# A change to a kernel

A Trainium2 kernel in raw Bass. Each change is traced through the code before it is run; then its result is given, and at the end why.

## The inputs

The reference program's inputs, by name, type and shape:

~~~text
x: float32 [4, 512, 512]
ctx_512: float32 [4, 512, 128]
L0_xattn_q_norm_w: float32 [512]
L0_xattn_k_norm_w: float32 [128]
L0_xattn_w_out: float32 [512, 512]
L0_ffn_W_router: float32 [512, 8]
L0_ffn_W_gate: float32 [512, 1376]
L0_ffn_W_up: float32 [512, 1376]
L0_ffn_W_down: float32 [1376, 512]
L0_ffn_sA_gate: float32 [512, 8]
L0_ffn_sB_gate: float32 [8, 1376]
L0_ffn_sA_up: float32 [512, 8]
L0_ffn_sB_up: float32 [8, 1376]
L0_ffn_sA_down: float32 [1376, 8]
L0_ffn_sB_down: float32 [8, 512]
L0_ffn_A_gate: float32 [8, 512, 8]
L0_ffn_B_gate: float32 [8, 8, 1376]
L0_ffn_A_up: float32 [8, 512, 8]
L0_ffn_B_up: float32 [8, 8, 1376]
L0_ffn_A_down: float32 [8, 1376, 8]
L0_ffn_B_down: float32 [8, 8, 512]
L0_ffn_expert_bias: float32 [8]
L1_xattn_W_k: float32 [128, 128]
L1_xattn_b_k: float32 [128]
L1_xattn_ln_gamma: float32 [512]
L1_xattn_ln_beta: float32 [512]
L1_ffn_router_w: float32 [64, 512]
L1_ffn_w_gate: float32 [64, 512, 192]
L1_ffn_w_up: float32 [64, 512, 192]
L1_ffn_w_down: float32 [64, 192, 512]
~~~

## The kernel

This version passes the check below. Parts that the changes do not touch are left out, as marked.

~~~python
import concourse.bass as bass
from concourse import mybir
F32 = mybir.dt.float32
F32R = mybir.dt.float32r
BF16 = mybir.dt.bfloat16
U32 = mybir.dt.uint32
ALU = mybir.AluOpType
ACT = mybir.ActivationFunctionType
AX = mybir.AxisListType.X
P = 128
B, T, C = 4, 512, 512
NT = T // P
KC = C // P
H, G = 16, 4
HPG = H // G
HD = C // H
CKV = G * HD
ROT = HD // 2
E0, R0 = 8, 8
LR = R0 * (E0 + 1)
DFF = 1376
NF = -(-DFF // P)
PJ = E0 + 2 * LR
WG, WU, WD = 0, P, KC * 2 * P
WBG, WBU, WAD = WD + C, WD + C + P, WD + C + 2 * P
WCOLS = WAD + LR
E1, K1, F1, CAP = 64, 8, 192, 128
FH = F1 // 2
NTOK = B * T
ROWS = NTOK + P
HROW = C + E1
EPS_LN, EPS_RMS, EPS_SIM = 1e-5, 1e-5, 1e-6
class Chain:
    def __init__(self, engine, sem, per, base=0):
        self.engine, self.sem, self.per, self.base, self.n = engine, sem, per, base, 0
    def __call__(self, instruction):
        self.n += 1
        instruction.then_inc(self.sem, 1)
        self.engine.wait_ge(self.sem, self.base + self.n)
    def end(self):
        assert self.n == self.per, (self.sem, self.n, self.per)
def build(nc, x, ctx_in, w, out, hx):
    place = {"at": 16896}
    def sb(name, shape, dt=F32):
        size = 1
        for s in shape[1:]:
            size *= s
        size = -(-size * mybir.dt.size(dt) // 32) * 32
        t = nc.alloc_sbuf_tensor_at(name, shape, dt, offset=place["at"])
        place["at"] += size
        assert place["at"] <= 229344, (name, place["at"])
        return t
    def sem(name):
        return nc.alloc_semaphore(name)
    PS = nc.alloc_psum_tensor("PS", [P, 8 * 512], F32)
    def bank(i, a=0, b=512, parts=P):
        return PS[0:parts, i * 512 + a:i * 512 + b]
    ident = sb("ident", [P, P])
    identb = sb("identb", [P, P], BF16)
    mask_qk = sb("mask_qk", [P, P], BF16)
    mask_kq = sb("mask_kq", [P, P], BF16)
    zrow = sb("zrow", [1, 512], BF16)
# ... lines 63 to 69 stand in the diff
    blockmask = sb("blockmask", [P, NT, P])
    sel = sb("sel", [P, HPG, P], F32R)
    cosw = sb("cosw", [P, NT, C])
    sinw = sb("sinw", [P, NT, C])
# ... lines 74 to 127 left out
    WRAW = [sb(f"WRAW{s}", [P, WCOLS]) for s in range(2)]
    WHI = [sb(f"WHI{s}", [P, WCOLS], F32R) for s in range(2)]
    WLO = [sb(f"WLO{s}", [P, WCOLS], F32R) for s in range(2)]
    SIL = sb("SIL", [P, T])
    HID = sb("HID", [P, T])
# ... lines 133 to 136 left out
    LXH = sb("LXH", [LR, 2, T], F32R)
# ... lines 138 to 171 left out
        return ap.rearrange("(a n) -> a n", a=1).broadcast_to([P, n])
    names = ("x_loaded ctx_loaded end_sp end_pool end_act end_dve end_pe alone_dve alone_pool alone_pe alone_sp "
             "qab_ready q_ready k_pre norm_in norm_out ctxT_ps ctxT_sb kv_ps kv_act kv_dve "
             "stack_ready stack_T stack_sb_a stack_sb_d v_ready s_ps s_max nm_ready mt_ps rm_ready "
# ... lines 176 to 186 stand in the diff
    scattered = sem("scattered")
    setup_loaded, setup_dve, setup_act, dummy_rows = (sem(n) for n in (
        "setup_loaded", "setup_dve", "setup_act", "dummy_rows"))
    n_loads = [0]
    with nc.Block() as block:
        @block.sync
        def _(sp):
            loads = [(ident, w["ident"]), (identb, w["identb"]), (mask_qk, w["mask_qk"]),
                     (mask_kq, w["mask_kq"]), (iota8, w["iota8"]), (dummy, w["dummy"]),
                     (revt, w["revt"]), (blockmask, w["blockmask"]), (sel_raw, w["sel"]),
                     (cq, w["cos_q"]), (sq, w["sin_q"]), (ck, w["cos_k"]), (sk, w["sin_k"]),
                     (wo_raw, w["wo"]), (ac_raw, w["acat"]), (bd_raw, w["bdown"]),
                     (wk, w["wk"]), (rw, w["rw"])]
            for dst, src in loads:
                n = len(src.shape)
                sp.dma_start(dst[(slice(None),) * n], src).then_inc(setup_loaded, 16)
            sp.dma_start(bk_col[:, :], w["bk"].rearrange("(p a) -> p a", a=1)).then_inc(setup_loaded, 16)
            for dst, src, n in ((bk_row, w["bk"], CKV), (gam, w["gamma"], T), (bet, w["beta"], T),
                                (ebias, w["ebias"], E0), (wq_bc, w["wq"], C), (wkn_bc, w["wkn"], CKV)):
                sp.dma_start(dst[:, :], bcast(src, n)).then_inc(setup_loaded, 16)
            n_loads[0] = len(loads) + 7
            sp.wait_ge(setup_dve, 3)
            sp.dma_start(hx[NTOK:ROWS, :], ZR[:, :]).then_inc(dummy_rows, 16)
            sp.dma_start(out[NTOK:ROWS, :], ZR[:, 0:C]).then_inc(dummy_rows, 16)
            sp.wait_ge(dummy_rows, 32)
        @block.vector
        def _(dve):
            step = Chain(dve, setup_dve, None)
# ... lines 215 to 220 stand in the diff
                                                     (cosk, sink, wkn_bc, ck, sk, G)):
                    def heads(ap, a, b):
                        return ap.rearrange("p (h d) -> p h d", h=nh)[:, :, a:b]
                    def table(ap, a, b):
                        return ap[:, t, a:b].unsqueeze(1).broadcast_to([P, nh, b - a])
                    step(dve.tensor_tensor(heads(tab_c[:, t, :], 0, HD), heads(wt[:, :], 0, HD),
                                           table(c_, 0, HD), ALU.mult))
                    step(dve.tensor_tensor(heads(tab_s[:, t, :], 0, ROT), heads(wt[:, :], ROT, HD),
                                           table(s_, 0, ROT), ALU.mult))
                    step(dve.tensor_tensor(heads(tab_s[:, t, :], ROT, HD), heads(wt[:, :], 0, ROT),
                                           table(s_, ROT, HD), ALU.mult))
            dve.wait_ge(setup_act, 4)
            step(dve.tensor_tensor(woL[:, :, :], wo_raw[:, :, :], woH[:, :, :], ALU.subtract))
            step(dve.tensor_tensor(acL[:, :, :], ac_raw[:, :, :], acH[:, :, :], ALU.subtract))
            step(dve.tensor_tensor(bdL[:, :], bd_raw[:, :], bdH[:, :], ALU.subtract))
        @block.gpsimd
        def _(pool):
            for name in S:
                if name not in BY_DMA:
                    pool.sem_inc(S[name], 1)
            for name in M:
                pool.sem_inc(M[name], 1)
        @block.scalar
        def _(act):
            act.wait_ge(setup_loaded, 16 * n_loads[0])
            for dst, src in ((woH, wo_raw), (acH, ac_raw), (sel, sel_raw)):
                act.activation(dst[:, :, :], src[:, :, :], ACT.Copy).then_inc(setup_act, 1)
            act.activation(bdH[:, :], bd_raw[:, :], ACT.Copy).then_inc(setup_act, 1)
    DVE_B, POOL_B, ACT_B, DVE_G, POOL_G = KSTEPS["dve"], KSTEPS["pool"], KSTEPS["act"], KSTEPS["g_dve"], KSTEPS["g_pool"]
    def batch_start(engine, b):
        for name in ("end_sp", "end_pool", "end_act", "end_dve", "end_pe"):
# ... lines 252 to 257 stand in the diff
            with sp.Fori(0, B) as b:
                batch_start(sp, b)
                alone(sp, "sp")
                sp.dma_start(CTX[:, :, :], rows(ctx_in[bass.ds(b * T, T), :], NT)).then_inc(S["ctx_loaded"], 16)
# ... lines 262 to 269 stand in the diff
                sp.dma_start(WRAW[1][:, :], w["ffn"][P:2 * P, :]).then_inc(w_loaded[1], 16)
                with sp.Fori(1, NF // 2) as i:
                    load_w(2 * i, 0)
                    load_w(2 * i + 1, 1)
                load_w(NF - 1, 0)
                sp.wait_ge(S["key_ready"], 1 + b + 1)
                alone(sp, "sp")
                sp.dma_start(rows(hx[bass.ds(b * T, T), :], NT), HN[:, :, :]).then_inc(S["hx_stored"], 16)
                sp.dma_start(rows(out[bass.ds(b * T, T), :], NT), X[:, :, :]).then_inc(S["out_stored"], 16)
                sp.wait_ge(S["hx_stored"], 16 * (b + 1))
                sp.wait_ge(S["out_stored"], 16 * (b + 1))
                sp.sem_inc(S["end_sp"], 1)
        @block.gpsimd
        def _(pool):
            step = Chain(pool, S["pool_step"], POOL_B)
            with pool.Fori(0, B) as b:
# ... lines 286 to 292 left out
                for t in range(NT):
                    pool.wait_ge(S["qab_ready"], 1 + NT * b + t + 1)
                    pool.tensor_tensor(QR[:, t, :], QA[:, t, :], QB[:, t, :], ALU.add).then_inc(S["q_ready"], 1)
# ... lines 296 to 299 left out
                with pool.Fori(0, G) as g:
# ... lines 301 to 308 left out
                    pool.tensor_tensor(ks[:, :, :, 1, :], kin, ks[:, :, :, 0, :], ALU.subtract).then_inc(S["stack_ready"], 1)
                    for n in range(HPG):
# ... lines 311 to 314 left out
                        pool.tensor_tensor(qs[:, :, 1, :, :], qin, qs[:, :, 0, :, :], ALU.subtract).then_inc(S["stack_ready"], 1)
# ... lines 316 to 319 left out
                    pool.tensor_copy(V5[:, :, 0:HD], CTX[:, :, bass.ds(g * HD, HD)]).then_inc(S["v_ready"], 1)
# ... lines 321 to 323 left out
                def hidden(f, slot):
                    pool.wait_ge(S["hid_ready"], 1 + b * NF + f + 1)
                    pool.wait_ge(S["dn_ps"], 1 + b * NF + f - 1)
                    hid_split(slot)
                def hid_split(slot):
                    alone(pool, "pool")
                    pool.tensor_copy(HH[slot][:, :], HID[:, :]).then_inc(S["hh_ready"], 1)
                def hidden_tail(f, slot):
                    pool.wait_ge(S["hh_ready"], 1 + b * NF + f + 1)
                    pool.tensor_tensor(HL[slot][:, :], HID[:, :], HH[slot][:, :], ALU.subtract).then_inc(S["hl_ready"], 1)
                pool.wait_ge(S["hid_ready"], 1 + b * NF + 1)
                pool.wait_ge(S["dn_ps"], 1 + b * NF)
# ... lines 336 to 348 left out
        def _(act):
            with act.Fori(0, B) as b:
                batch_start(act, b)
                act.wait_ge(S["ctxT_ps"], 1 + b + 1)
                act.activation(XN[:, 0, :], bank(0), ACT.Copy).then_inc(S["ctxT_sb"], 1)
                act.wait_ge(S["kv_ps"], 1 + b + 1)
                act.activation(KVT[:, :], bank(1), ACT.Identity, bias=bk_col[:, 0:1]).then_inc(S["kv_act"], 1)
                with act.Fori(0, G) as g:
                    gi = b * G + g
                    for i, (item, dst) in enumerate(((0, KST), (1, QST[0]), (3, QST[2]))):
                        act.wait_ge(S["stack_T"], 1 + 5 * gi + item + 1)
                        act.activation(dst[:, :], bank(item), ACT.Copy).then_inc(S["stack_sb_a"], 1)
                    for j in range(NT):
                        act.wait_ge(S["st_ps"], 1 + NT * gi + j + 1)
                        n = (NT - j) * P
                        if j == 0:
                            src = PS[:, 4 * 512:8 * 512].rearrange("p (n q) -> p n q", n=HPG)
                        elif j == 1:
                            src = PS[:, 0:4 * 512].rearrange("p (n q) -> p n q", n=HPG)[:, :, 0:n]
                        elif j == 2:
                            src = PS[:, 4 * 512:6 * 512].rearrange("p (n q) -> p n q", n=HPG)
                        else:
                            src = bank(6).rearrange("p (n q) -> p n q", n=HPG)
                        act.activation(PTj(j), src, ACT.Exp).then_inc(S["pt_ready"], 1)
                for t in range(NT):
                    act.wait_ge(S["oT_ps"], 1 + NT * b + t + 1)
                    act.activation(OTH[:, :, t * P:(t + 1) * P], bank(t).rearrange("p (k q) -> p k q", k=KC),
                                   ACT.Copy).then_inc(S["oT_hi"], 1)
                act.wait_ge(S["op_ps"], 1 + NT * (b + 1))
                for t in range(NT):
                    act.wait_ge(S["xT_ps"], 1 + NT * b + t + 1)
                    act.activation(XTH[:, :, t * P:(t + 1) * P], bank(t).rearrange("p (k q) -> p k q", k=KC),
# ... lines 381 to 409 stand in the diff
                    act.wait_ge(S["xT3_ps"], 1 + NT * b + t + 1)
                    act.activation(XTF[:, :, t * P:(t + 1) * P], bank(t).rearrange("p (k q) -> p k q", k=KC),
                                   ACT.Copy).then_inc(S["xT3_sb"], 1)
                act.wait_ge(S["o1_ps"], 1 + b + 1)
                act.activation(OT1[:, :], bank(4), ACT.Copy, scale=float(C) ** -0.5).then_inc(S["o1_sb"], 1)
# ... lines 415 to 418 left out
                for t in range(NT):
                    act.wait_ge(S["xT4_ps"], 1 + NT * b + t + 1)
                    act.activation(XTF[:, :, t * P:(t + 1) * P], bank(4 + t).rearrange("p (k q) -> p k q", k=KC),
                                   ACT.Copy).then_inc(S["xT4_sb"], 1)
# ... lines 423 to 427 left out
        def _(dve):
            step = Chain(dve, S["dve_step"], DVE_B)
            gstep = Chain(dve, S["g_dve"], DVE_G)
            with dve.Fori(0, B) as b:
                step.base, step.n = b * DVE_B, 0
                batch_start(dve, b)
                def sig(instruction, name, value):
                    instruction.then_inc(S[name], 1)
                    dve.wait_ge(S[name], 1 + value)
# ... lines 437 to 452 left out
                dve.wait_ge(S["ctx_loaded"], 16 * (b + 1))
# ... lines 454 to 459 left out
                dve.wait_ge(S["x_loaded"], 16 * (b + 1))
# ... lines 461 to 491 left out
                with dve.Fori(0, G) as g:
# ... lines 493 to 497 left out
                    for i, (t, lo) in enumerate(((3, 0), (2, 4), (1, 0), (0, 2))):
                        dve.wait_ge(S["s_ps"], 1 + NT * gi + i + 1)
                        n = (t + 1) * P
                        if t >= 2:
                            src = PS[:, lo * 512:(lo + 4) * 512].rearrange("p (n k) -> p n k", n=HPG)[:, :, 0:n]
                        else:
                            src = PS[:, lo * 512:lo * 512 + HPG * n].rearrange("p (n k) -> p n k", n=HPG)
# ... lines 505 to 576 left out
                for t in range(NT):
                    ins = dve.tensor_tensor(LG[:, t, :, :], PA[:, t, E0:PJ].rearrange("p (h r) -> p h r", h=2),
                                            WX[:, t, :].unsqueeze(1).broadcast_to([P, 2, LR]), ALU.mult)
                    if t < NT - 1:
# ... lines 581 to 610 stand in the diff
                dve.wait_ge(S["ld_hi"], 1 + b + 1)
                sig(dve.tensor_tensor(LDL[:, :], bank(3, parts=LR), LDH[:, :], ALU.subtract), "ld_lo", b + 1)
                for t in range(NT):
                    dve.wait_ge(S["ffn_ps"], 1 + NT * b + t + 1)
                    sig(dve.tensor_tensor(X[:, t, :], bank(4 + t), X[:, t, :], ALU.add), "x2_ready", NT * b + t + 1)
# ... lines 616 to 653 left out
                step(dve.tensor_tensor(SR[:, :, :], MK[:, :, :], SC[:, :, :], ALU.mult))
                step(dve.tensor_reduce(sm[2][:, :], SR[:, :, :], AX, ALU.add))
                step(dve.tensor_scalar(sm[3][:, :], sm[2][:, :], 1e-20, None, ALU.add))
                step(dve.reciprocal(sm[2][:, :], sm[3][:, :]))
# ... lines 658 to 664 stand in the diff
        @block.tensor
        def _(pe):
            def three(dst, a, b_, first, last, **kw):
                pe.matmul(dst, a[0], b_[0], start=first, stop=False, **kw)
                pe.matmul(dst, a[0], b_[1], start=False, stop=False, **kw)
                return pe.matmul(dst, a[1], b_[0], start=False, stop=last, **kw)
            with pe.Fori(0, B) as b:
                batch_start(pe, b)
                pe.wait_ge(S["ctx_loaded"], 16 * (b + 1))
# ... lines 674 to 686 left out
                with pe.Fori(0, G) as g:
# ... lines 688 to 723 left out
                    pe.transpose(bank(3, 0, P), NM2[:, :], ident[:, :]).then_inc(S["mt_ps"], 1)
# ... lines 725 to 764 left out
                for t in range(NT):
# ... lines 766 to 768 left out
                        mm = three(bank(4 + t // 2, (t % 2) * 256, (t % 2) * 256 + PJ),
                                   (XTH[:, k, sl], XTL[:, k, sl]), (acH[:, k, :], acL[:, k, :]), k == 0, k == KC - 1)
                    if t % 2:
# ... lines 772 to 778 stand in the diff
                            c0 = k * 2 * P + h * P
                            three(bank(bk), (hi[:, c0:c0 + P], lo[:, c0:c0 + P]), (XTH[:, k, :], XTL[:, k, :]),
                                  k == 0, False)
                        c0 = WBG + h * P
                        three(bank(bk), (hi[0:LR, c0:c0 + P], lo[0:LR, c0:c0 + P]), (LXH[:, h, :], LXL[:, h, :]),
# ... lines 784 to 789 stand in the diff
                        three(bank(2, t * LR, (t + 1) * LR), (HH[slot][:, sl], HL[slot][:, sl]),
                              (hi[:, WAD:WAD + LR], lo[:, WAD:WAD + LR]), False, False, skip_group_check=True)
                        mm = three(bank(4 + t), (HH[slot][:, sl], HL[slot][:, sl]),
                                   (hi[:, WD:WD + C], lo[:, WD:WD + C]), False, False, skip_group_check=True)
                    mm.then_inc(S["dn_ps"], 1)
                pe.wait_ge(S["lg_ready"], 1 + b + 1)
                for h in range(2):
                    for t in range(NT):
                        mm = pe.transpose(bank(6 + h, t * P, (t + 1) * P, parts=LR), LG[:, t, h, :], ident[:, :])
                    mm.then_inc(S["lx_ps"], 1)
# ... lines 800 to 804 left out
                alone(pe, "pe")
                with pe.Fori(0, NF // 2) as i:
                    for d in (1, 2):
                        gate_up(2 * i + d, d % 2)
# ... lines 809 to 814 stand in the diff
                    mm = three(bank(2, t * LR, (t + 1) * LR), (HH[slot][:, sl], HL[slot][:, sl]),
                               (hi[:, WAD:WAD + LR], lo[:, WAD:WAD + LR]), False, True, skip_group_check=True)
                mm.then_inc(S["ha_ps"], 1)
# ... lines 818 to 821 left out
                mm.then_inc(S["dn_ps"], 1)
# ... lines 823 to 856 left out
                alone(pe, "pe")
                for t in range(NT):
                    mm = pe.transpose(bank(1, t * P, (t + 1) * P, parts=E1), MK[:, t, :], ident[:, :])
                mm.then_inc(S["mk_ps"], 1)
# ... lines 861 to 913 stand in the diff
            def load(e, s):
                sp.dma_start(W1[s][:, :, :], w["w1"][bass.ds(e * P, P), :].rearrange(
                    "p (k f) -> p k f", k=KC)).then_inc(w1_loaded[s], 16)
                sp.dma_start(W2[s][:, :, :], w["w2"][bass.ds(e * FH, FH), :].rearrange(
                    "p (h c) -> p h c", h=2)).then_inc(w2_loaded[s], 16)
            for s in range(NW):
                load(s, s)
            with sp.Fori(1, E1 // NW) as i:
                for s in range(NW):
                    sp.wait_ge(M["y_ps"], 1 + i * NW + s + 1 - NW)
                    alone(sp, "sp")
                    sp.wait_ge(w1_loaded[s], 16 * i)
                    sp.wait_ge(w2_loaded[s], 16 * i)
                    alone(sp, "sp")
# ... lines 928 to 938 stand in the diff
                                        ).then_inc(gathered[s], 16)
            def scatter(e, s, first=False):
                if not first:
                    pool.wait_ge(scattered, 16 * e)
                    alone(pool, "pool")
                pool.sem_inc(M["added"], 1)
# ... lines 945 to 1038 stand in the diff
    c = {}
    c["ident"] = np.eye(P, dtype=np.float32)
    bf = mybir.dt.np(BF16)
    c["identb"] = np.eye(P).astype(bf)
# ... lines 1043 to 1047 left out
    c["revt"] = np.tile(2 * NTOK - np.arange(NTOK, dtype=np.float32), (E1, 1))
# ... lines 1049 to 1112 left out
~~~

## The check

Each version is built for the chip and then run in the instruction-level simulator with its race detector on. The run must end, and the outputs must be finite and agree with the reference within bounds. A version can fail by a data race, a semaphore race, a deadlock, NaN or inf, wrong values, a read of memory that it has not written, or a refusal by the build. The simulator fills memory that was never written with NaN and refuses most reads of bytes that still belong to an earlier tile.

## Change 1, to the kernel above

~~~diff
--- before.py
+++ after.py
@@ -63,7 +63,9 @@
     iota8 = sb("iota8", [P, E0])
     dummy = sb("dummy", [P, 1])
     revt = sb("revt", [E1, NTOK])
-    KEY = sb("KEY", [E1, NTOK])
+    KEYS = [sb(f"KEYS{i}", [E1, CAP + T]) for i in range(2)]
+    LST = sb("LST", [E1, CAP])
+    next8 = sb("next8", [E1, 8])
     mhalf = sb("mhalf", [P, 8])
     IDX = sb("IDX", [P, E1], U32)
     part3_base = place["at"]
@@ -176,11 +178,11 @@
              "st_ps pt_ready pv_ps o_ready "
              "oT_ps oT_hi oT_lo op_ps x1_ready "
              "xn_ready xT_ps xT_hi xT_lo pj_ps pa_ready sig_ready lg_ready lx_ps lx_hi lx_lo "
-             "w_hi w_lo gate_ps up_ps sil_ready hid_ready hh_ready hl_ready dn_ps ha_ps "
+             "wg_hi wg_lo wd_hi wd_lo gate_ps up_ps sil_ready hid_ready hh_ready hl_ready dn_ps ha_ps "
              "ld_ready ld_ps ld_hi ld_lo ffn_ps x2_ready "
              "xn3_ready xT3_ps xT3_sb o1_ps o1_sb sim_ps y_ready e_ready x3_ready "
              "xn4_ready xT4_ps xT4_sb lgt_ps lgt_max lgt_exp mk_ready mk_ps key_ready "
-             "hx_stored out_stored dve_step pool_step g_dve g_pool").split()
+             "hx_stored out_stored dve_step pool_step g_dve g_pool list_dve").split()
     S = {n: sem(n) for n in names}
     w_loaded = [sem("w_loaded0"), sem("w_loaded1")]
     M = {n: sem("m_" + n) for n in ("idx xgt_ps xgt_sb gu_ps sil wc hm hmt_ps hmt_sb y_ps y_sb added".split())}
@@ -215,6 +217,8 @@
             step(dve.memset(ZR[:, :], 0.0))
             step(dve.memset(zrow[:, :], 0.0))
             step(dve.memset(mhalf[:, :], -0.5))
+            step(dve.memset(LST[:, :], 0.0))
+            step(dve.memset(KEYS[0][:, CAP:CAP + T], 0.0))
             dve.wait_ge(setup_loaded, 16 * n_loads[0])
             for t in range(NT):
                 for tab_c, tab_s, wt, c_, s_, nh in ((cosw, sinw, wq_bc, cq, sq, H),
@@ -252,6 +256,16 @@
             engine.wait_ge(S[name], 1 + b)
     def alone(engine, name):
         engine.sem_inc(S["alone_" + name], 1)
+    def list_round(dve, n, c):
+        step = Chain(dve, S["list_dve"], 6, n * 6)
+        for h in range(2):
+            src, dst = KEYS[h], KEYS[1 - h]
+            alone(dve, "dve")
+            step(dve.max(next8[:, :], src[:, :]))
+            alone(dve, "dve")
+            step(dve.match_replace(dst[:, :], next8[:, :], src[:, :], -1.0))
+            step(dve.tensor_copy(LST[:, bass.ds(16 * c + 8 * h, 8)], next8[:, :]))
+        step.end()
     with nc.Block() as block:
         @block.sync
         def _(sp):
@@ -262,8 +276,10 @@
                 sp.dma_start(XIN[:, :, :], rows(x[bass.ds(b * T, T), :], NT)).then_inc(S["x_loaded"], 16)
                 sp.wait_ge(S["x1_ready"], 1 + NT * (b + 1))
                 def load_w(f, slot):
-                    sp.wait_ge(S["w_hi"], 1 + b * NF + f - 1)
-                    sp.wait_ge(S["w_lo"], 1 + b * NF + f - 1)
+                    sp.wait_ge(S["wg_hi"], 1 + b * NF + f - 1)
+                    sp.wait_ge(S["wg_lo"], 1 + b * NF + f - 1)
+                    sp.wait_ge(S["wd_hi"], 1 + b * NF + f - 1)
+                    sp.wait_ge(S["wd_lo"], 1 + b * NF + f - 1)
                     alone(sp, "sp")
                     sp.dma_start(WRAW[slot][:, :], w["ffn"][bass.ds(f * P, P), :]).then_inc(w_loaded[slot], 16)
                 sp.dma_start(WRAW[0][:, :], w["ffn"][0:P, :]).then_inc(w_loaded[0], 16)
@@ -381,29 +397,34 @@
                                    ACT.Copy).then_inc(S["xT_hi"], 1)
                 act.wait_ge(S["pa_ready"], 1 + b + 1)
                 act.activation(r8[0][:, :, :], PA[:, :, 0:E0], ACT.Exp, scale=-1.0).then_inc(S["sig_ready"], 1)
-                def whi(f, slot, loads):
+                N0, N1 = NF // 2 + 1, NF // 2
+                def wg_hi(f, slot, loads):
                     act.wait_ge(w_loaded[slot], 16 * loads)
-                    act.activation(WHI[slot][:, :], WRAW[slot][:, :], ACT.Copy).then_inc(S["w_hi"], 1)
-                N0, N1 = NF // 2 + 1, NF // 2
-                whi(0, 0, b * N0 + 1)
-                for h in range(2):
-                    act.wait_ge(S["lx_ps"], 1 + 2 * b + h + 1)
-                    act.activation(LXH[:, h, :], bank(6 + h, parts=LR), ACT.Copy).then_inc(S["lx_hi"], 1)
-                whi(1, 1, b * N1 + 1)
+                    act.activation(WHI[slot][:, 0:WD], WRAW[slot][:, 0:WD], ACT.Copy).then_inc(S["wg_hi"], 1)
+                def wd_hi(slot):
+                    act.activation(WHI[slot][:, WD:WCOLS], WRAW[slot][:, WD:WCOLS], ACT.Copy).then_inc(S["wd_hi"], 1)
                 def silu(f):
                     act.wait_ge(S["gate_ps"], 1 + b * NF + f + 1)
                     act.wait_ge(S["hid_ready"], 1 + b * NF + f)
                     act.activation(SIL[:, :], bank(0), ACT.Silu).then_inc(S["sil_ready"], 1)
-                silu(0)
+                def chunk(f, slot, next_loads):
+                    if next_loads is not None:
+                        act.wait_ge(S["up_ps"], 1 + b * NF + f)
+                        wg_hi(f + 1, 1 - slot, next_loads)
+                    if not (isinstance(f, int) and f < 2):
+                        act.wait_ge(S["dn_ps"], 1 + b * NF + f - 1)
+                    wd_hi(slot)
+                    silu(f)
+                wg_hi(0, 0, b * N0 + 1)
+                for h in range(2):
+                    act.wait_ge(S["lx_ps"], 1 + 2 * b + h + 1)
+                    act.activation(LXH[:, h, :], bank(6 + h, parts=LR), ACT.Copy).then_inc(S["lx_hi"], 1)
+                chunk(0, 0, b * N1 + 1)
                 with act.Fori(0, NF // 2 - 1) as i:
                     for d in (1, 2):
-                        act.wait_ge(S["dn_ps"], 1 + b * NF + 2 * i + d)
-                        whi(None, (d + 1) % 2, (b * N0 + i + 2) if d == 1 else (b * N1 + i + 2))
-                        silu(2 * i + d)
-                act.wait_ge(S["dn_ps"], 1 + b * NF + NF - 2)
-                whi(None, 0, (b + 1) * N0)
-                silu(NF - 2)
-                silu(NF - 1)
+                        chunk(2 * i + d, d % 2, (b * N0 + i + 2) if d == 1 else (b * N1 + i + 2))
+                chunk(NF - 2, 1, (b + 1) * N0)
+                chunk(NF - 1, 0, None)
                 act.wait_ge(S["ld_ps"], 1 + b + 1)
                 act.activation(LDH[:, :], bank(3, parts=LR), ACT.Copy).then_inc(S["ld_hi"], 1)
                 for t in range(NT):
@@ -581,30 +602,32 @@
                         step(ins)
                     else:
                         sig(ins, "lg_ready", b + 1)
-                def wlo(n, slot):
-                    dve.wait_ge(S["w_hi"], 1 + b * NF + n + 1)
-                    sig(dve.tensor_tensor(WLO[slot][:, :], WRAW[slot][:, :], WHI[slot][:, :], ALU.subtract),
-                        "w_lo", b * NF + n + 1)
-                def hid(n):
-                    dve.wait_ge(S["sil_ready"], 1 + b * NF + n + 1)
-                    dve.wait_ge(S["up_ps"], 1 + b * NF + n + 1)
-                    dve.wait_ge(S["hl_ready"], 1 + b * NF + n)
-                    sig(dve.tensor_tensor(HID[:, :], SIL[:, :], bank(1), ALU.mult), "hid_ready", b * NF + n + 1)
-                wlo(0, 0)
+                def w_rest(n, slot, a, z, hi, lo):
+                    dve.wait_ge(S[hi], 1 + b * NF + n + 1)
+                    sig(dve.tensor_tensor(WLO[slot][:, a:z], WRAW[slot][:, a:z], WHI[slot][:, a:z], ALU.subtract),
+                        lo, b * NF + n + 1)
+                def chunk(f, slot, last=False):
+                    if not last:
+                        w_rest(f + 1, 1 - slot, 0, WD, "wg_hi", "wg_lo")
+                    w_rest(f, slot, WD, WCOLS, "wd_hi", "wd_lo")
+                    dve.wait_ge(S["sil_ready"], 1 + b * NF + f + 1)
+                    dve.wait_ge(S["up_ps"], 1 + b * NF + f + 1)
+                    dve.wait_ge(S["hl_ready"], 1 + b * NF + f)
+                    sig(dve.tensor_tensor(HID[:, :], SIL[:, :], bank(1), ALU.mult), "hid_ready", b * NF + f + 1)
+                w_rest(0, 0, 0, WD, "wg_hi", "wg_lo")
                 for h in range(2):
                     dve.wait_ge(S["lx_hi"], 1 + 2 * b + h + 1)
                     sig(dve.tensor_tensor(LXL[:, h, :], bank(6 + h, parts=LR), LXH[:, h, :], ALU.subtract),
                         "lx_lo", 2 * b + h + 1)
-                wlo(1, 1)
-                hid(0)
+                step(dve.tensor_copy(KEYS[0][:, 0:CAP], LST[:, :]))
+                chunk(0, 0)
                 alone(dve, "dve")
                 with dve.Fori(0, NF // 2 - 1) as i:
                     for d in (1, 2):
-                        wlo(2 * i + d + 1, (d + 1) % 2)
-                        hid(2 * i + d)
-                wlo(NF - 1, 0)
-                hid(NF - 2)
-                hid(NF - 1)
+                        chunk(2 * i + d, d % 2)
+                        list_round(dve, (NF // 2 - 1) * 2 * b + 2 * i + d - 1, 2 * i + d - 1)
+                chunk(NF - 2, 1)
+                chunk(NF - 1, 0, last=True)
                 dve.wait_ge(S["ha_ps"], 1 + b + 1)
                 sig(dve.tensor_tensor(LG[:, :, 0, :], bank(2, 0, NT * LR).rearrange("p (t r) -> p t r", t=NT),
                                       WX[:, :, :], ALU.mult), "ld_ready", b + 1)
@@ -658,7 +681,7 @@
                 step(dve.tensor_tensor(HN[:, :, C:HROW], SR[:, :, :],
                                        sm[2][:, :].unsqueeze(2).broadcast_to([P, NT, E1]), ALU.mult))
                 dve.wait_ge(S["mk_ps"], 1 + b + 1)
-                sig(dve.tensor_tensor(KEY[:, bass.ds(b * T, T)], bank(1, parts=E1), revt[:, bass.ds(b * T, T)],
+                sig(dve.tensor_tensor(KEYS[0][:, CAP:CAP + T], bank(1, parts=E1), revt[:, bass.ds(b * T, T)],
                                       ALU.mult), "key_ready", b + 1)
                 dve.sem_inc(S["end_dve"], 1)
             step.end()
@@ -772,7 +795,7 @@
                         mm.then_inc(S["pj_ps"], 1)
                 def gate_up(f, slot):
                     hi, lo = WHI[slot], WLO[slot]
-                    pe.wait_ge(S["w_lo"], 1 + b * NF + f + 1)
+                    pe.wait_ge(S["wg_lo"], 1 + b * NF + f + 1)
                     for h, (bk, free, done) in enumerate(((0, "sil_ready", "gate_ps"), (1, "hid_ready", "up_ps"))):
                         pe.wait_ge(S[free], 1 + b * NF + f)
                         for k in range(KC):
@@ -784,6 +807,7 @@
                               False, True).then_inc(S[done], 1)
                 def down(f, slot):
                     hi, lo = WHI[slot], WLO[slot]
+                    pe.wait_ge(S["wd_lo"], 1 + b * NF + f + 1)
                     pe.wait_ge(S["hl_ready"], 1 + b * NF + f + 1)
                     for t in range(NT):
                         sl = slice(t * P, (t + 1) * P)
@@ -809,6 +833,7 @@
                         down(2 * i + d - 1, (d + 1) % 2)
                 slot = (NF - 1) % 2
                 hi, lo = WHI[slot], WLO[slot]
+                pe.wait_ge(S["wd_lo"], 1 + b * NF + NF)
                 pe.wait_ge(S["hl_ready"], 1 + b * NF + NF)
                 for t in range(NT):
                     sl = slice(t * P, (t + 1) * P)
@@ -861,53 +886,33 @@
                 pe.wait_ge(S["key_ready"], 1 + b + 1)
                 pe.sem_inc(S["end_pe"], 1)
     place["at"] = part3_base
-    LST = sb("LST", [E1, CAP])
-    KEY2 = sb("KEY2", [E1, NTOK])
-    next8 = [sb(f"next8_{h}", [E1, 8]) for h in range(2)]
     LT = sb("LT", [P, E1])
     lv = sb("lv", [P, E1])
-    list_step, list_ready, list_ps = sem("list_step"), sem("list_ready"), sem("list_ps")
-    W1 = [sb(f"W1_{s}", [P, KC, 2 * F1]) for s in range(4)]
-    W2 = [sb(f"W2_{s}", [FH, 2, C]) for s in range(4)]
-    with nc.Block() as block:
-        @block.vector
-        def _(dve):
-            with dve.Fori(0, CAP // 16) as i:
-                step = Chain(dve, list_step, 6, i * 6)
-                for h, (src, dst) in enumerate(((KEY, KEY2), (KEY2, KEY))):
-                    step(dve.max(next8[h][:, :], src[:, :]))
-                    alone(dve, "dve")
-                    step(dve.match_replace(dst[:, :], next8[h][:, :], src[:, :], -1.0))
-                    step(dve.tensor_copy(LST[:, bass.ds(i * 16 + 8 * h, 8)], next8[h][:, :]))
-                    alone(dve, "dve")
-                step.end()
-            done = CAP // 16 * 6
-            dve.memset(lv[:, :], 0.0).then_inc(list_ready, 1)
-            dve.wait_ge(list_ps, 1)
-            dve.wait_ge(list_ready, 1)
-            step = Chain(dve, list_step, 5, done)
-            lt = bank(0, 0, E1)
-            step(dve.tensor_scalar(lv[:, :], lt, 0.0, None, ALU.is_gt))
-            step(dve.tensor_scalar(LT[:, :], lt, -1.0, float(2 * NTOK), ALU.mult, ALU.add))
-            step(dve.tensor_scalar(LT[:, :], LT[:, :], dummy[:, 0:1], None, ALU.subtract))
-            step(dve.tensor_tensor(LT[:, :], LT[:, :], lv[:, :], ALU.mult))
-            step(dve.tensor_scalar(IDX[:, :], LT[:, :], dummy[:, 0:1], None, ALU.add))
-        @block.tensor
-        def _(pe):
-            pe.wait_ge(list_ready, 1)
-            pe.transpose(bank(0, 0, E1), LST[:, :], ident[0:E1, 0:E1]).then_inc(list_ps, 1)
-    IDX1 = [sb(f"IDX1_{s}", [P, 1], U32) for s in range(4)]
-    XG = [sb(f"XG{s}", [P, HROW]) for s in range(4)]
+    NW, NX = 8, 8
+    W1 = [sb(f"W1_{s}", [P, KC, 2 * F1]) for s in range(NW)]
+    W2 = [sb(f"W2_{s}", [FH, 2, C]) for s in range(NW)]
+    IDX1 = [sb(f"IDX1_{s}", [P, 1], U32) for s in range(NX)]
+    XG = [sb(f"XG{s}", [P, HROW]) for s in range(NX)]
     XGT = [sb(f"XGT{s}", [P, KC, P]) for s in range(2)]
     WC = [sb(f"WC{s}", [P, 1]) for s in range(2)]
     SL = [sb(f"SL{s}", [P, F1]) for s in range(2)]
     HM = [sb(f"HM{s}", [P, F1]) for s in range(2)]
     HMT = [sb(f"HMT{s}", [FH, 2, P]) for s in range(2)]
-    YE = [sb(f"YE{s}", [P, C]) for s in range(2)]
-    w1_loaded = [sem(f"w1_loaded{s}") for s in range(4)]
-    w2_loaded = [sem(f"w2_loaded{s}") for s in range(4)]
-    gathered = [sem(f"gathered{s}") for s in range(4)]
-    NW = 4
+    YE = [sb(f"YE{s}", [P, C]) for s in range(4)]
+    lst_ready, lst_ps, idx_ready = sem("lst_ready"), sem("lst_ps"), sem("idx_ready")
+    w1_loaded = [sem(f"w1_loaded{s}") for s in range(NW)]
+    w2_loaded = [sem(f"w2_loaded{s}") for s in range(NW)]
+    gathered = [sem(f"gathered{s}") for s in range(NX)]
+    AHEAD = 4
+    def experts(engine, body, start, stop):
+        rounds = (stop - start) // NW
+        def call(i, d):
+            body((i * NW + start + d), (start + d) % NW, i + (start + d) // NW)
+        with engine.Fori(0, rounds) as i:
+            for d in range(NW):
+                call(i, d)
+        for e in range(start + rounds * NW, stop):
+            body(e, e % NW, e // NW)
     with nc.Block() as block:
         @block.sync
         def _(sp):
@@ -928,11 +933,10 @@
                     load(i * NW + s, s)
         @block.gpsimd
         def _(pool):
-            def gather(e, s, ahead):
+            def gather(e, s):
                 alone(pool, "pool")
                 pool.tensor_copy(IDX1[s][:, :], IDX[:, bass.ds(e, 1)]).then_inc(M["idx"], 1)
-            def start_gather(n, s):
-                pool.wait_ge(M["idx"], 1 + n)
+                pool.wait_ge(M["idx"], 1 + e + 1)
                 alone(pool, "pool")
                 pool.indirect_dma_start(out=XG[s][:, :], out_offset=None, in_=hx,
                                         in_offset=bass.IndirectOffsetOnAxis(ap=IDX1[s][:, 0:1], axis=0),
@@ -945,94 +949,140 @@
                 pool.wait_ge(M["y_sb"], 1 + e + 1)
                 alone(pool, "pool")
                 pool.indirect_dma_start(out=out, out_offset=bass.IndirectOffsetOnAxis(ap=IDX1[s][:, 0:1], axis=0),
-                                        in_=YE[s % 2][:, :], in_offset=None, compute_op=ALU.add,
+                                        in_=YE[s % 4][:, :], in_offset=None, compute_op=ALU.add,
                                         ).then_inc(scattered, 16)
-            def expert(e, s, first=False, last=False):
-                if not last:
-                    ahead = (s + 2) % NW
-                    pool.wait_ge(M["hm"], 1 + e)
-                    if not first:
-                        pool.wait_ge(scattered, 16 * e)
-                    gather(e + 2, ahead, None)
-                    start_gather(e + 3, ahead)
-                scatter(e, s, first)
-            for s in range(2):
-                gather(s, s, 0)
-                start_gather(s + 1, s)
-            for s in range(NW):
-                expert(s, s, first=(s == 0))
+            def expert(e, s, r):
+                scatter(e, s)
+                pool.wait_ge(M["hm"], 1 + e + AHEAD - NX + 1)
+                gather(e + AHEAD, (s + AHEAD) % NX)
+            pool.wait_ge(idx_ready, 1)
+            for e in range(AHEAD):
+                gather(e, e)
+            for e in range(AHEAD):
+                scatter(e, e, first=(e == 0))
+                gather(e + AHEAD, e + AHEAD)
             alone(pool, "pool")
-            with pool.Fori(1, E1 // NW - 1) as i:
-                for s in range(NW):
-                    expert(i * NW + s, s)
-            for s in range(NW):
-                expert(E1 - NW + s, s, last=(s >= 2))
+            experts(pool, expert, AHEAD, E1 - AHEAD)
+            for e in range(E1 - AHEAD, E1):
+                scatter(e, e % NX)
             pool.wait_ge(scattered, 16 * E1)
         @block.tensor
         def _(pe):
-            with pe.Fori(0, E1 // NW) as i:
-                for s in range(NW):
-                    e = i * NW + s
-                    u = s % 2
-                    pe.wait_ge(gathered[s], 16 * (i + 1))
-                    pe.wait_ge(M["xgt_sb"], 1 + e)
-                    for k in range(KC):
-                        mm = pe.transpose(bank(u, k * P, (k + 1) * P), XG[s][:, k * P:(k + 1) * P], ident[:, :])
-                    mm.then_inc(M["xgt_ps"], 1)
-                    pe.wait_ge(w1_loaded[s], 16 * (i + 1))
-                    pe.wait_ge(M["xgt_sb"], 1 + e + 1)
-                    pe.wait_ge(M["hm"], 1 + e)
-                    for k in range(KC):
-                        mm = pe.matmul(bank(2 + u, 0, 2 * F1), XGT[u][:, k, :], W1[s][:, k, :], start=(k == 0),
-                                       stop=(k == KC - 1))
-                    mm.then_inc(M["gu_ps"], 1)
-                    pe.wait_ge(M["hm"], 1 + e + 1)
-                    for h in range(2):
-                        mm = pe.transpose(bank(4 + u, h * P, (h + 1) * P, parts=FH), HM[u][:, h * FH:(h + 1) * FH],
-                                          ident[:, :])
-                    mm.then_inc(M["hmt_ps"], 1)
-                    pe.wait_ge(w2_loaded[s], 16 * (i + 1))
-                    pe.wait_ge(M["hmt_sb"], 1 + e + 1)
-                    pe.wait_ge(M["y_sb"], 1 + e)
-                    for h in range(2):
-                        mm = pe.matmul(bank(6 + u), HMT[u][:, h, :], W2[s][:, h, :], start=(h == 0), stop=(h == 1))
-                    mm.then_inc(M["y_ps"], 1)
+            def rows_T(e, s, r):
+                pe.wait_ge(gathered[s], 16 * (r + 1))
+                pe.wait_ge(M["xgt_sb"], 1 + e - 1 if not isinstance(e, int) or e > 1 else 1)
+                for k in range(KC):
+                    mm = pe.transpose(bank(s % 2, k * P, (k + 1) * P), XG[s][:, k * P:(k + 1) * P], ident[:, :])
+                mm.then_inc(M["xgt_ps"], 1)
+            def gate_up(e, s, r):
+                pe.wait_ge(w1_loaded[s], 16 * (r + 1))
+                pe.wait_ge(M["xgt_sb"], 1 + e + 1)
+                pe.wait_ge(M["hm"], 1 + e - 1 if not isinstance(e, int) or e > 1 else 1)
+                for k in range(KC):
+                    mm = pe.matmul(bank(2 + s % 2, 0, 2 * F1), XGT[s % 2][:, k, :], W1[s][:, k, :], start=(k == 0),
+                                   stop=(k == KC - 1))
+                mm.then_inc(M["gu_ps"], 1)
+            def hidden_T(e, s):
+                pe.wait_ge(M["hm"], 1 + e + 1)
+                pe.wait_ge(M["hmt_sb"], 1 + e)
+                for h in range(2):
+                    mm = pe.transpose(bank(4 + s % 2, h * P, (h + 1) * P, parts=FH), HM[s % 2][:, h * FH:(h + 1) * FH],
+                                      ident[:, :])
+                mm.then_inc(M["hmt_ps"], 1)
+            def down(e, s, r):
+                pe.wait_ge(w2_loaded[s], 16 * (r + 1))
+                pe.wait_ge(M["hmt_sb"], 1 + e + 1)
+                pe.wait_ge(M["y_sb"], 1 + e)
+                for h in range(2):
+                    mm = pe.matmul(bank(6 + s % 2), HMT[s % 2][:, h, :], W2[s][:, h, :], start=(h == 0), stop=(h == 1))
+                mm.then_inc(M["y_ps"], 1)
+            pe.wait_ge(lst_ready, 1)
+            pe.transpose(bank(0, 0, E1), LST[:, :], ident[0:E1, 0:E1]).then_inc(lst_ps, 1)
+            pe.wait_ge(idx_ready, 1)
+            rows_T(0, 0, 0)
+            gate_up(0, 0, 0)
+            rows_T(1, 1, 0)
+            def expert(e, s, r):
+                last = isinstance(e, int) and e == E1 - 1
+                gate_up(e, s, r)
+                hidden_T(e - 1, (s - 1) % NW)
+                if not last:
+                    rows_T(e + 1, (s + 1) % NW, r + (s + 1) // NW)
+                down(e - 1, (s - 1) % NW, r if s else r - 1)
+            experts(pe, expert, 1, E1)
+            hidden_T(E1 - 1, NW - 1)
+            down(E1 - 1, NW - 1, E1 // NW - 1)
         @block.scalar
         def _(act):
-            with act.Fori(0, E1 // NW) as i:
-                for s in range(NW):
-                    e = i * NW + s
-                    u = s % 2
-                    act.wait_ge(M["xgt_ps"], 1 + e + 1)
-                    act.wait_ge(M["gu_ps"], 1 + e)
-                    act.activation(XGT[u][:, :, :], bank(u).rearrange("p (k q) -> p k q", k=KC),
-                                   ACT.Copy).then_inc(M["xgt_sb"], 1)
-                    act.wait_ge(M["gu_ps"], 1 + e + 1)
-                    act.wait_ge(M["hm"], 1 + e)
-                    act.activation(SL[u][:, :], bank(2 + u, 0, F1), ACT.Silu).then_inc(M["sil"], 1)
-                    act.wait_ge(M["y_ps"], 1 + e + 1)
-                    act.wait_ge(M["added"], 1 + e)
-                    act.activation(YE[u][:, :], bank(6 + u), ACT.Copy).then_inc(M["y_sb"], 1)
+            def rows_T(e, u):
+                act.wait_ge(M["xgt_ps"], 1 + e + 1)
+                act.wait_ge(M["gu_ps"], 1 + e - 1 if not isinstance(e, int) or e > 1 else 1)
+                act.activation(XGT[u][:, :, :], bank(u).rearrange("p (k q) -> p k q", k=KC),
+                               ACT.Copy).then_inc(M["xgt_sb"], 1)
+            def silu(e, u):
+                act.wait_ge(M["gu_ps"], 1 + e + 1)
+                act.wait_ge(M["hm"], 1 + e - 1 if not isinstance(e, int) or e > 1 else 1)
+                act.activation(SL[u][:, :], bank(2 + u, 0, F1), ACT.Silu).then_inc(M["sil"], 1)
+            def down(e, s):
+                act.wait_ge(M["y_ps"], 1 + e + 1)
+                if not isinstance(e, int) or e > 3:
+                    act.wait_ge(M["added"], 1 + e - 3)
+                act.activation(YE[s % 4][:, :], bank(6 + s % 2), ACT.Copy).then_inc(M["y_sb"], 1)
+            rows_T(0, 0)
+            silu(0, 0)
+            rows_T(1, 1)
+            def expert(e, s, r):
+                silu(e, s % 2)
+                if not (isinstance(e, int) and e == E1 - 1):
+                    rows_T(e + 1, (s + 1) % 2)
+                down(e - 1, (s - 1) % NW)
+            for e in range(1, 5):
+                expert(e, e, 0)
+            experts(act, expert, 5, E1)
+            down(E1 - 1, NW - 1)
         @block.vector
         def _(dve):
-            with dve.Fori(0, E1 // NW) as i:
-                for s in range(NW):
-                    e = i * NW + s
-                    u = s % 2
-                    dve.wait_ge(gathered[s], 16 * (i + 1))
-                    dve.wait_ge(M["hmt_ps"], 1 + e)
-                    dve.tensor_copy(WC[u][:, :], XG[s][:, bass.ds(C + e, 1)]).then_inc(M["wc"], 1)
-                    dve.wait_ge(M["wc"], 1 + e + 1)
-                    dve.wait_ge(M["sil"], 1 + e + 1)
-                    dve.scalar_tensor_tensor(out=HM[u][:, :], in0=SL[u][:, :], scalar=WC[u][:, 0:1],
-                                             in1=bank(2 + u, F1, 2 * F1), op0=ALU.mult,
-                                             op1=ALU.mult).then_inc(M["hm"], 1)
-                    dve.wait_ge(M["hmt_ps"], 1 + e + 1)
-                    dve.wait_ge(M["y_ps"], 1 + e)
-                    dve.tensor_copy(HMT[u][:, :, :], bank(4 + u, 0, 2 * P, parts=FH).rearrange(
-                        "p (h q) -> p h q", h=2)).then_inc(M["hmt_sb"], 1)
-BY_DMA = {"x_loaded", "ctx_loaded", "hx_stored", "out_stored", "dve_step", "g_dve", "g_pool"}
-KSTEPS = {"dve": 152, "pool": 0, "act": 0, "g_dve": 5, "g_pool": 6}
+            dve.tensor_copy(KEYS[0][:, 0:CAP], LST[:, :]).then_inc(lst_ready, 1)
+            dve.wait_ge(lst_ready, 1)
+            done = B * (NF // 2 - 1) * 2
+            alone(dve, "dve")
+            with dve.Fori(0, CAP // 16) as i:
+                list_round(dve, done + i, i)
+            dve.wait_ge(S["list_dve"], 6 * (done + CAP // 16))
+            dve.memset(lv[:, :], 0.0).then_inc(lst_ready, 1)
+            dve.wait_ge(lst_ps, 1)
+            dve.wait_ge(lst_ready, 2)
+            step = Chain(dve, S["list_dve"], 4, 6 * (done + CAP // 16))
+            lt = bank(0, 0, E1)
+            step(dve.tensor_scalar(lv[:, :], lt, 0.0, None, ALU.is_gt))
+            step(dve.tensor_scalar(LT[:, :], lt, -1.0, float(2 * NTOK), ALU.mult, ALU.add))
+            step(dve.tensor_scalar(LT[:, :], LT[:, :], dummy[:, 0:1], None, ALU.subtract))
+            step(dve.tensor_tensor(LT[:, :], LT[:, :], lv[:, :], ALU.mult))
+            dve.tensor_scalar(IDX[:, :], LT[:, :], dummy[:, 0:1], None, ALU.add).then_inc(idx_ready, 1)
+            def gated(e, s, r):
+                u = s % 2
+                dve.wait_ge(M["hm"], 1 + e - 1 if not isinstance(e, int) or e > 1 else 1)
+                dve.tensor_copy(WC[u][:, :], XG[s][:, bass.ds(C + e, 1)]).then_inc(M["wc"], 1)
+                dve.wait_ge(M["wc"], 1 + e + 1)
+                dve.wait_ge(M["sil"], 1 + e + 1)
+                dve.scalar_tensor_tensor(out=HM[u][:, :], in0=SL[u][:, :], scalar=WC[u][:, 0:1],
+                                         in1=bank(2 + u, F1, 2 * F1), op0=ALU.mult,
+                                         op1=ALU.mult).then_inc(M["hm"], 1)
+            def hidden_T(e, u):
+                dve.wait_ge(M["hmt_ps"], 1 + e + 1)
+                dve.wait_ge(M["y_ps"], 1 + e - 1 if not isinstance(e, int) or e > 1 else 1)
+                dve.tensor_copy(HMT[u][:, :, :], bank(4 + u, 0, 2 * P, parts=FH).rearrange(
+                    "p (h q) -> p h q", h=2)).then_inc(M["hmt_sb"], 1)
+            dve.wait_ge(gathered[0], 16)
+            gated(0, 0, 0)
+            def expert(e, s, r):
+                hidden_T(e - 1, (s - 1) % 2)
+                dve.wait_ge(gathered[s], 16 * (r + 1))
+                gated(e, s, r)
+            experts(dve, expert, 1, E1)
+            hidden_T(E1 - 1, 1)
+BY_DMA = {"x_loaded", "ctx_loaded", "hx_stored", "out_stored", "dve_step", "g_dve", "g_pool", "list_dve"}
+KSTEPS = {"dve": 153, "pool": 0, "act": 0, "g_dve": 5, "g_pool": 6}
 def shape_constants():
     import numpy as np
     p = np.arange(P)
~~~

### Trace

1. Hunks in order.
 - Allocation: KEY becomes KEYS[0..1] [64, 640]. LST and one next8 move below part3_base.
 - Names: w_hi/w_lo split into wg_hi, wg_lo, wd_hi, wd_lo; list_dve added.
 - Setup: memsets of LST and KEYS[0][:, 128:640].
 - list_round: 6 chained DVE steps on S["list_dve"].
 - SP load_w: four waits instead of two.
 - ACT FFN: wg_hi on columns 0:WD, wd_hi on WD:WCOLS, and chunk().
 - DVE FFN: w_rest on the same two ranges, the copy KEYS[0] <- LST, and list_round in the loop.
 - DVE key write goes to KEYS[0][:, CAP:].
 - PE: gate_up waits wg_lo; down and the tail wait wd_lo.
 - Part 3: one block, NW = NX = 8, four YE, lst_ready/lst_ps/idx_ready, and experts() with skewed stages.
 - KSTEPS dve 152 -> 153, and BY_DMA gains list_dve.

2. Constants: NF = ceil(1376/128) = 11 and NF//2 = 5, so the FFN loop has 4 trips of two chunks. KC = 4, so WD = 4*2*128 = 1024. WBG = 1024+512 = 1536, WBU = 1664, WAD = 1792, and LR = 8*9 = 72 gives WCOLS = 1864. The halves are therefore 0:1024 and 1024:1864.

3. Space. Below the base, KEY took 8192 bytes. The new tensors take 2*2560 + 512 + 32 = 5664, so the base falls. Part 3 takes W1 49152, W2 32768, IDX1 256, XG 18432, XGT 4096, WC 64, SL 1536, HM 1536, HMT 2048, YE 8192, LT and lv 512. The sum is 118592, far below the 212448 bytes from 16896 to 229344, with small constants under it. The growth is fifteen semaphores, and the printed name lists come to under the 256 on the core, of which some are reserved. Closed.

4. List rounds. In batch b, `n` = 8b + 2i + d - 1 and `c` = 2i + d - 1. Trip i=0, d=1 gives c=0; i=3, d=2 gives c=7, which writes LST columns 112:128. Eight rounds give 128 entries. Bases are 6n: 0 for the first round and 186 for n = 31, ending at 192. Part 3 starts at done = 4*8 = 32, base 192, and ends at 240. The last Chain has base 240 and four steps. list_dve is in BY_DMA, so it starts at 0. The counts agree.

5. Does a round read unwritten bytes? KEYS[0][:, 128:640] is memset in setup, and columns 0:128 are copied from LST (also memset) before chunk(0). KEYS[1] is written whole by the first match_replace before its max. The single next8 is safe, since each step waits before the next. The key write of batch b follows that batch's eight rounds in DVE order, each waited. One added `step` per batch explains 153. setup_dve >= 3 still covers the first three memsets only, as before.

6. Is the merge right numerically? The candidates are the running 128 plus 512 new keys, and the top 128 of those carries forward. The largest 128 of all 2048 keys survive this, and the fill values are not above 0, which `is_gt` 0.0 masks out. The fourth batch is merged in part 3. Closed.

7. ACT hi halves. `act.wait_ge(S["up_ps"], 1 + b * NF + f)` precedes wg_hi(f+1). Writing slot 1-f%2 needs gate_up(f-1) finished: count f of up_ps says so. wd_hi(f) waits dn_ps for f-1 completions, which is down(f-2), the previous user of the slot. For f = 0 and 1 of a later batch, batch_start covers the previous batch. The reload by SP of chunk f waits for f-1 of all four counters, meaning chunk f-2 was split. Closed for WRAW.

8. Which columns does gate_up read? Its k loop reads `c0 = k * 2 * P + h * P`, at most 896+128 = 1024, inside the first half. Next stand `c0 = WBG + h * P` and `three(bank(bk), (hi[0:LR, c0:c0 + P], lo[0:LR, c0:c0 + P]), ...`. For h=0 that is 1536:1664 and for h=1 it is 1664:1792. Both are in WD:WCOLS, written by `wd_hi` and by w_rest with "wd_hi","wd_lo".

9. What orders that read after those writes? gate_up waits `pe.wait_ge(S["wg_lo"], 1 + b * NF + f + 1)` and sil_ready/hid_ready of the previous chunk. The name wd_lo appears on PE only in down() and the tail. Left-out lines are unchanged and cannot hold the new name. Trip f=0, b=0: wg_hi(0), then wg_lo(0), brings wg_lo to 2. PE may enter gate_up(0) once LXH/LXL are ready. ACT after the second LXH copy does wg_hi(1) and only then wd_hi(0). DVE does the KEYS copy, wg_lo(1), then wd_lo(0). PE meanwhile has twelve k matmuls for h=0 and then reads WHI[0][0:72, 1536:1664]. No semaphore joins the two sides.

10. Could some indirect chain close it? silu(f) waits gate_ps and comes after wd_hi(f) on ACT, so it orders nothing toward PE for chunk f's own bias read. In the middle, f=5: gate_up(5) needs hid_ready of chunk 4, and the DVE issues w_rest(6, wg) and w_rest(5, wd) after HID(4). Those writes to slot 1 are after the point PE waits for, so the bias read of chunk 5 is again unordered with wd_hi(5) and wd_lo(5). For f=10, wd_lo(10) is likewise later than HID(9). The fault stands on every chunk. If PE gets there first at f=0 the bytes still belong to an earlier tile; if later, the values are right but the pair is still unordered.

11. Part 3 start. DVE: `dve.tensor_copy(KEYS[0][:, 0:CAP], LST[:, :]).then_inc(lst_ready, 1)`, then eight rounds writing LST, then memset lv raises lst_ready to 2, and DVE waits `lst_ready, 2`. PE: `pe.wait_ge(lst_ready, 1)` and then transposes LST. Value 1 is reached before the rounds. PE reads all of LST while DVE `tensor_copy(LST[...])` writes it, with no order until lst_ps, which DVE waits for only after the rounds. This is a second race, and it would also give a stale list.

12. Expert pipeline. experts(1, 64): 7 trips cover e = 1..56, rest 57..63. Pool 4..60: 7 trips exactly. ACT 5..64: e = 5..60, rest 61..63. PE at e=8, s=0: down(7, 7, r-1) waits 16*r = 16, right. YE reuse: e=4 waits added 1+1; pool increments added inside scatter(1) after scattered >= 16, so scatter(0) is done. The gather of e+4 into slot s+4 waits hm through e-4 and follows the previous scatter that used IDX1 of that slot: at e=4, scatter(4) waited for scattered 64, so slot 0 is free. XG[0] was last read by the transposes before hm of 0 and by gated(0). Closed.

13. Weighing. The gate/up bias columns read with only wg_lo waited for (steps 8 to 10) come first, in the first batch, unordered on every schedule. The LST transpose (step 11) is a second, later one. A read of an earlier tile's bytes at f=0 is possible, if PE outruns ACT and DVE by its twelve matmuls, but the missing order is certain. The forecast is a data race on WHI/WLO columns 1536:1792 between PE and ACT/DVE.

Verdict before the run: it fails with a data race (chance of passing: 3 in 100).

### Result

The version failed with a data race.

~~~text
RaceCondition: Single-core race (core 0)
READ(WHI0_123) without proper synchronization with prior op WRITE(WHI0_123) which is Activation instruction #48, but this READ is only synchronized with Activation instructions through #46.
Prior Instruction I-847 : ACT Activation out=[dt.float32r@WHI0_123_set+1024:[[1864, 128], [1, 840]]] in=[dt.float32@WRAW0_121_set+1024:[[1864, 128], [1, 840]], 0, 1, 0] func=ActivationFunctionType.Copy  update:S[wd_hi]++1
Current Instruction I-2576 :  PE Matmult out=[dt.float32@PS_set:[[4096, 128], [1, 512]]] in=[dt.float32r@LXH_135_set:[[1024, 72], [1, 512]], dt.float32r@WHI0_123_set+1536:[[1864, 72], [1, 128]]] start_tensor_calc=False stop_tensor_calc=False tile_size=(128, 128) tile_position=(0, 0) 
~~~

## Trying a fix

Steps 8 to 10 found this fault. ACT #48 is `wd_hi(0)`, which writes `WHI0` columns 1024:1864. The PE matmul reads from +1536, the gate bias, knowing ACT only through #46. `gate_up` needs `wd_lo` before its bias products. The patch also mends step 11 and a short `added` wait.

~~~diff
--- before.py
+++ after.py
@@ -803,4 +803,5 @@
                             three(bank(bk), (hi[:, c0:c0 + P], lo[:, c0:c0 + P]), (XTH[:, k, :], XTL[:, k, :]),
                                   k == 0, False)
+                        pe.wait_ge(S["wd_lo"], 1 + b * NF + f + 1)
                         c0 = WBG + h * P
                         three(bank(bk), (hi[0:LR, c0:c0 + P], lo[0:LR, c0:c0 + P]), (LXH[:, h, :], LXL[:, h, :]),
@@ -997,5 +998,5 @@
                     mm = pe.matmul(bank(6 + s % 2), HMT[s % 2][:, h, :], W2[s][:, h, :], start=(h == 0), stop=(h == 1))
                 mm.then_inc(M["y_ps"], 1)
-            pe.wait_ge(lst_ready, 1)
+            pe.wait_ge(lst_ready, 2)
             pe.transpose(bank(0, 0, E1), LST[:, :], ident[0:E1, 0:E1]).then_inc(lst_ps, 1)
             pe.wait_ge(idx_ready, 1)
@@ -1027,5 +1028,5 @@
                 act.wait_ge(M["y_ps"], 1 + e + 1)
                 if not isinstance(e, int) or e > 3:
-                    act.wait_ge(M["added"], 1 + e - 3)
+                    act.wait_ge(M["added"], 1 + e - 2)
                 act.activation(YE[s % 4][:, :], bank(6 + s % 2), ACT.Copy).then_inc(M["y_sb"], 1)
             rows_T(0, 0)
~~~

`wd_lo(f)` follows `wd_hi(f)`, so one wait orders both reads. Neither needs `gate_up(f)`, only `down(f-2)`, which PE issues earlier, so no cycle arises. `lst_ready` 2 follows all list rounds. `added` starts at 1 and rises before each scatter is issued, so only 1 + e - 2 proves scatter e-4 finished; e = 63 had no other cover. Left-out lines and the new list arithmetic remain the risk. Chance of passing: 82 in 100.

The patched version passed the check.

The run confirms that all three edits together pass; none was tested alone, and no chip ran the patched version. The wait cures the bias fault. It gives up overlap: chunk f's up products also wait for the whole `wd_lo` half. Separate bias copies could be another mend.

"only `down(f-2)`" is false: ACT also waits for `up_ps` of f-1, likewise earlier. "no other cover" is too strong: gather 63 follows scatter 59's reads within each ring.

## Why change 1 failed

The deciding rule is in the Trainium skill's architecture page: engines are ordered only through semaphores. Before the change one `w_hi`/`w_lo` pair covered all `WCOLS` columns, bias blocks included. A chip could read stale bias weights, or at f=0 an earlier tile's bytes, when PE gets there first (not run).

For the `LST` transpose, a wait for a count that is reached before the list rounds does not order the read after those rounds.

The trace in hindsight. The forecast was right; steps 8 to 10 decided it, with the right columns, operand and missing wait.

Step 10 is false in "Those writes to slot 1": for f=5 the `wg` subtraction of chunk 6 goes to slot 0, and only the `wd` one to slot 1.

Step 12 is false in "pool increments added inside scatter(1)" for the wait 1+1: `added` starts at 1, scatter(0) makes it 2 and scatter(1) makes it 3. The order for e=4 comes instead from gather(5), issued after scatter(1) waited for `scattered` >= 16. At e=63 no later gather exists, and step 12 named no cover for scatter(59), so "Closed" was too quick. No run reported a race there, and the patched version waits for one count more.

Step 11's second race, the `LST` transpose at `lst_ready` 1, stands in the code but no run reported it. The patched version lacks it, waiting for 2.

To carry over. When one semaphore over a packed weight tile is split into two by column range, compute every consumer's column offsets, the bias blocks included, and check that each read is ordered after the writes of every range it touches, by its own wait or through a chain of waits.
